# A change to a kernel

A Trainium2 kernel in raw Bass. Each change is traced through the code before it is run; then its result is given, and at the end why.

## The inputs

The reference program's inputs, by name, type and shape:

~~~text
L0_attn_x: float32 [8, 256, 128]
L0_attn_w_qkv: float32 [384, 128]
L0_attn_w_out: float32 [128, 128]
L0_ffn_w_gate_w: float32 [128, 8]
L0_ffn_w_gate_b: float32 [8]
L0_ffn_W1: float32 [8, 128, 32]
L0_ffn_b1: float32 [8, 32]
L0_ffn_W2: float32 [8, 32, 128]
L0_ffn_b2: float32 [8, 128]
L1_attn_w_kv_down: float32 [128, 128]
L1_attn_w_kv_up: float32 [128, 2048]
L1_attn_w_q: float32 [128, 1024]
L1_attn_w_out: float32 [1024, 128]
L1_ffn_w_in: float32 [512, 128]
L1_ffn_w_out: float32 [128, 256]
L1_ffn_w1: float32 [512, 128]
L1_ffn_w2: float32 [8, 128, 256]
L1_ffn_wg: float32 [2, 128]
L1_ffn_we: float32 [8, 128]
L1_ffn_gb: float32 [2]
L1_ffn_eb: float32 [8]
~~~

## The kernel

This version passes the check below. Parts that the changes do not touch are left out, as marked.

~~~python
from contextlib import ExitStack
import concourse.bass as bass
from concourse import mybir
F32 = mybir.dt.float32
F32R = mybir.dt.float32r
BF16 = mybir.dt.bfloat16
ALU = mybir.AluOpType
ACT = mybir.ActivationFunctionType
AX_X = mybir.AxisListType.X
B, S, D = 8, 256, 128
C = S // 128
NT = B * C
LH, LD = 16, 8
E = 8
SUB = 32
K_TOP = S // 2
NH, HD = 16, 64
# ... lines 18 to 22 left out
KV = LH * (LD + 1) * LD
CUTS = dict(down=128, kup=NH * HD, vup=NH * HD, q=NH * HD, out=NP * D, hid=1024, exp=2048, ffn=256)
CHUNK = sum(CUTS.values()) // NT
# ... lines 26 to 28 left out
def build(nc, x_in, wqkv0, wout0, wgate0, bgate0, w1_0, b1_0, w2_0, b2_0, wcut, wgate1, bgate1,
          c_ident, c_identb, c_causal, c_maskneg, c_expand, c_rows, c_sel2, c_desc, out):
    with ExitStack() as ctx:
        def sb(name, shape, dt=F32):
            return ctx.enter_context(nc.sbuf_tensor(name, shape, dt))
        def sem(name):
            return ctx.enter_context(nc.semaphore(name))
        X = sb("X", [128, NT, D])
        wqkv = sb("wqkv", [128, 3 * D])
        wo0 = sb("wo0", [128, D])
        wg0 = sb("wg0", [128, E])
        bg0 = sb("bg0", [128, E])
        w1a = sb("w1a", [128, 2, 128])
        b1a = sb("b1a", [128, 2])
        w2a = sb("w2a", [128, 2, D])
        b2a = sb("b2a", [B * E, D])
        wstage = sb("wstage", [128, 2, CHUNK])
        whi, wlo = (sb(n, [128, NT * CHUNK], F32R) for n in ("whi", "wlo"))
        at, parts = 0, {}
        for name, cols in CUTS.items():
            parts[name] = (whi[:, at:at + cols], wlo[:, at:at + cols])
            at += cols
        whic, wloc = (w[:, :].rearrange("p (k c) -> p k c", k=NT) for w in (whi, wlo))
        (wd_hi, wd_lo), (wk_hi, wk_lo), (wv_hi, wv_lo), (wq_hi, wq_lo) = (parts[n] for n in ("down", "kup", "vup", "q"))
        (wo_hi, wo_lo), (wh_hi, wh_lo), (we_hi, we_lo), (wf_hi, wf_lo) = (parts[n] for n in ("out", "hid", "exp", "ffn"))
        wg1 = sb("wg1", [128, 10])
        bg1 = sb("bg1", [128, 10])
        ident = sb("ident", [128, 128])
        identb = sb("identb", [128, 128], BF16)
        causal = sb("causal", [128, 128])
        maskneg = sb("maskneg", [128, 128], BF16)
# ... lines 60 to 67 stand in the diff
        veps = sb("veps", [128, NT])
        rstd = sb("rstd", [128, NT])
        neghalf = sb("neghalf", [128, NT])
        rstd3 = rstd[:, :, None]
        xn = sb("xn", [128, C, D])
        xT = sb("xT", [128, S])
        oT = sb("oT", [128, S])
        early = sb("early", [128, 2 * C * NH * (HD + 1)])
        mid = sb("mid", [128, 2 * 2 * 512])
# ... lines 77 to 86 stand in the diff
        gate = sb("gate", [128, NT, E])
        ga, gb_, gc, gd = (sb(f"g{i}", [128, NT, E]) for i in range(4))
        gm = sb("gm", [128, NT, 1])
        gs = sb("gs", [128, NT, 1])
        dsum = sb("dsum", [128, C * E])
        route = sb("route", [128, C, B, E])
        rank = [sb(f"rank{i}", [B * E, S]) for i in range(2)]
        top8 = sb("top8", [B * E, 8])
        selb = sb("selb", [B * E, S], BF16)
# ... lines 96 to 111 stand in the diff
        y_hi, y_lo = sb("y_hi", [128, S], F32R), sb("y_lo", [128, S], F32R)
        x3_hi, x3_lo = x2_hi, x2_lo
        prod = early[:, 0:2048].rearrange("p (c e d) -> p c e d", c=C, e=E)
        th = early[:, 2080:3104].rearrange("p (n t) -> p n t", n=4)
        hg = early[:, 3104:4128].rearrange("p (n t) -> p n t", n=4)
        hT_hi, hT_lo = (r[:, :, :, :].rearrange("p (n a) h t -> p n (a h) t", n=2) for r in (kk2, qq2))
        sums = mid[:, :].rearrange("p (c a) -> p c a", c=C)
        acc4 = sums[:, :, 0:512].rearrange("p c (e d) -> p c e d", e=4)
        acc2 = sums[:, :, 512:768].rearrange("p c (e d) -> p c e d", e=2)
        acc1 = sums[:, :, 768:896]
        PS = ctx.enter_context(nc.psum_tensor("PS", [128, 8, 512], F32))
        block = ctx.enter_context(nc.Block())
        names = """ld_x0 ld_x1 ld_x2 ld_x3 ld_w0 ld_w1 ld_st0 ld_st1 ones w_split w_hi out_done
            s1_va s1_rs s3_va s3_rs s3_res nh s1_xn s1_xn1 s1_xT s1_xTs s1_qkv s1_rel s1_exp s1_vs s1_phi s1_kv s1_pre s1_mul
# ... lines 126 to 132 stand in the diff
        s = {n: sem(n) for n in names}
        apart_regs = []
        def wait_apart(eng, *waits):
            values = []
            for _, value in waits:
                if not isinstance(value, int):
                    own = eng.alloc_register(f"apart{len(apart_regs)}")
                    apart_regs.append(own)
                    eng.reg_mov(own, value)
                    value = own
                values.append(value)
            eng.wait_ge(s["ld_x0"], 16)
            for (name, _), value in zip(waits, values):
                eng.wait_ge(s[name], value)
# ... lines 147 to 173 left out
        def tiles(eng, stages):
            pipeline(eng, stages, C, NT, 3, 1, 4)
        def pairs(eng, stages):
            pipeline(eng, stages, NP, NK, 2, 1, LAST_LAG)
# ... lines 178 to 181 left out
        def from_(k, n):
            return not isinstance(k, int) or k >= n
# ... lines 184 to 191 left out
        def mm3(pe, dst, w, m, start=True, stop=True, skip=False):
            pe.matmul(dst, w[0], m[1], start=start, stop=False, skip_group_check=skip)
            pe.matmul(dst, w[1], m[0], start=False, stop=False, skip_group_check=skip)
            return pe.matmul(dst, w[0], m[0], start=False, stop=stop, skip_group_check=skip)
        @block.sync
        def _(sp):
            for n in range(4):
                sp.dma_start(X[:, 4 * n:4 * n + 4, :], x_in[:, 4 * n:4 * n + 4, :]).then_inc(s[f"ld_x{n}"], 16)
                if n == 0:
                    for dst, src in ((ident, c_ident), (wqkv, wqkv0)):
                        sp.dma_start(dst[:], src).then_inc(s["ld_w0"], 16)
            for dst, src in ((causal, c_causal), (wo0, wout0), (wg0, wgate0)):
                sp.dma_start(dst[:], src).then_inc(s["ld_w0"], 16)
            for n in range(2):
# ... lines 206 to 213 stand in the diff
                    sp.dma_start(wstage[:, c, :], wcut[:, C * b + c, :]).then_inc(s[f"ld_st{c}"], 16)
            with sp.Fori(0, B) as b:
                sp.wait_ge(s["f_y"], b + 1)
                sp.dma_start(out[:, b, :, :], X[:, :, :].rearrange("p (b c) d -> p b c d", c=C)[:, b, :, :]).then_inc(s["out_done"], 16)
            sp.wait_ge(s["out_done"], 16 * B)
        Xb = X[:, :, :].rearrange("p (b c) d -> p b c d", c=C)
        gcb = gc[:, :, :].rearrange("p (b c) e -> p b c e", c=C)
        gateb = gate[:, :, :].rearrange("p (b c) e -> p b c e", c=C)
        @block.gpsimd
        def _(pool):
            pool.memset(v9[:, :, LD, :], 1.0)
            pool.memset(ones[:], 1.0).then_inc(s["ones"], 1)
            pool.memset(neghalf[:], -0.5).then_inc(s["nh"], 1)
            pool.wait_ge(s["nh"], 1)
            def root(stage, n, tiles=C):
                pool.wait_ge(s[stage + "_va"], n)
                pool.tensor_tensor(rstd[:, 0:tiles], veps[:, 0:tiles], neghalf[:, 0:tiles], ALU.pow).then_inc(s[stage + "_rs"], 1)
            def key_values(k, c, b):
# ... lines 232 to 237 left out
                slot = kv[:, b % 2, :] if c == 0 else kv[:, 2, :]
                pool.tensor_tensor(slot.rearrange("p (e h d) -> p e h d", e=LD + 1, h=LH),
                                   v9[:, c, :, :][:, :, :, None].broadcast_to([128, LD + 1, LH, LD]),
                                   qk[:, c, D:2 * D].rearrange("p (h d) -> p h d", h=LH)[:, None, :, :].broadcast_to([128, LD + 1, LH, LD]),
                                   ALU.mult).then_inc(s["s1_kv"], 1)
            def cut_low(k, c, b):
                pool.wait_ge(s["w_hi"], k + 1)
                pool.tensor_tensor(wloc[:, k, :], wstage[:, c, :], whic[:, k, :].bitcast(F32), ALU.subtract).then_inc(s["w_split"], 1)
            root("s1", 1, NT)
# ... lines 247 to 254 stand in the diff
                root("s3", b + 1)
# ... lines 256 to 261 stand in the diff
                pool.affine_select(out=blk, in_=blk, compare_op=ALU.is_ge, fill=0.0, base=0,
                                   pattern=[[0, 4], [1, 128]], channel_multiplier=-1).then_inc(s["a_msk"], 1)
            def latents(b):
                pool.tensor_copy(ls_hi[:], lat_hi[:, b, :])
                pool.tensor_copy(ls_lo[:], lat_lo[:, b, :]).then_inc(s["a_ls"], 1)
            def next_latents(k, p, b):
                for seq, g in value_steps(p, b):
                    if g == 0:
                        if from_(seq, 1):
                            wait_apart(pool, ("a_v", NV * seq))
                        latents(seq)
            def root3(k, p, b):
# ... lines 274 to 280 stand in the diff
                    pool.wait_ge(s["f_pr"], 2 * n + 2)
                    pool.tensor_tensor(acc4[:, c], prod[:, c, 0:4, :], prod[:, c, 4:8, :], ALU.add).then_inc(s["f_ad"], 1)
                    pool.wait_ge(s["f_ad"], 2 * n + 1)
                    pool.tensor_tensor(acc2[:, c], acc4[:, c, 0:2, :], acc4[:, c, 2:4, :], ALU.add).then_inc(s["f_ad"], 1)
                    if c == 0 and from_(b, 1):
                        pool.wait_ge(s["f_y"], b)
                    pool.wait_ge(s["f_ad"], 2 * n + 2)
                    pool.tensor_tensor(acc1[:, c], acc2[:, c, 0, :], acc2[:, c, 1, :], ALU.add).then_inc(s["f_s1"], 1)
            add_experts(0)
# ... lines 290 to 292 left out
        def _(act):
            def turned_output(k, c, b):
# ... lines 295 to 297 left out
                act.copy(oT[:, 128 * c:128 * c + 128], PS[:, 6, 128:256]).then_inc(s["s1_oTs"], 1)
            def turned_tokens(k, c, b):
# ... lines 300 to 302 left out
                act.copy(xT[:, 128 * c:128 * c + 128], PS[:, 6, 0:128]).then_inc(s["s1_xTs"], 1)
            def exponentials(k, c, b):
                act.wait_ge(s["s1_qkv"], k + 1)
                act.activation(neg[:], PS[:, 7, 0:2 * D], ACT.Relu, scale=-1.0).then_inc(s["s1_rel"], 1)
                if from_(k, 2):
                    act.wait_ge(s["s1_kv"], k - 1)
                act.copy(v9[:, c, 0:LD, :], PS[:, 7, 2 * D:3 * D].rearrange("p (h e) -> p e h", h=LH)).then_inc(s["s1_vs"], 1)
# ... lines 310 to 312 left out
                act.activation(ex[:, c, :], neg[:], ACT.Exp, scale=-1.0).then_inc(s["s1_exp"], 1)
            def cut_high(k, c, b):
                act.wait_ge(s[f"ld_st{c}"], 16 * (b + 1))
                act.copy(whic[:, k, :], wstage[:, c, :]).then_inc(s["w_hi"], 1)
            act.wait_ge(s["ones"], 1)
            tiles(act, ((4, turned_output), (1, exponentials), (1, cut_high), (0, turned_tokens)))
            def turned1(b, par, _):
# ... lines 320 to 322 left out
                act.copy((xT, oT)[par][:], PS[:, par, 0:S]).then_inc(s["s1_x1s"], 1)
                act.copy(x1T[:, b, :], PS[:, par, 0:S]).then_inc(s["s1_x1s"], 1)
            def logits1(b, par, _):
                act.wait_ge(s["s1_lg"], b + 1)
                act.copy(gateb[:, b, :, :], PS[:, 2 + par, 0:C * E].rearrange("p (c e) -> p c e", c=C)).then_inc(s["s1_lgs"], 1)
            sequences(act, ((0, turned1), (1, logits1)))
            act.wait_ge(s["s2_d"], 1)
            act.activation(gb_[:], ga[:], ACT.Exp).then_inc(s["s2_e"], 1)
            act.wait_ge(s["ld_w1"], 16 * 13)
            act.wait_ge(s["s1_o"], NT)
            def gelu(b, par, _):
                act.wait_ge(s["s3_h"], b + 1)
                for half in range(2):
# ... lines 336 to 341 stand in the diff
            def high_latents(b, par, _):
                act.wait_ge(s["s3_lat"], b + 1)
                act.copy(lat_hi[:, b, :], PS[:, 4, 0:S]).then_inc(s["s3_lhi"], 1)
            short(act, ((2, high_tokens), (3, high_latents)))
            act.wait_ge(s["ones"], 2)
            def high_parts(k, p, b):
                act.wait_ge(s["a_proj"], k + 1)
                if from_(k, 4):
                    act.wait_ge(s["a_st"], k - 3)
                for h in range(2):
                    for half in range(2):
                        last = act.activation(qq2[64 * half:64 * half + 64, p % 4, h, :], PS[64 * h:64 * h + 64, 0, 0:S], ACT.Copy,
                                              scale=float(HD) ** -0.5)
                for h in range(2):
                    last = act.copy(kk2[0:64, p % 4, h, :], PS[64 * h:64 * h + 64, 0, S:2 * S])
# ... lines 357 to 366 stand in the diff
                    act.wait_ge(s["a_y"], k - 1)
                act.activation(pT[:, p % 2, :, 0:384], PS[:, 3:5, 0:384], ACT.Exp).then_inc(s["a_exp"], 1)
            def keep_values(b, g):
                act.wait_ge(s["a_v"], NV * b + g + 1)
                if from_(b, 2):
                    act.wait_ge(s["a_y"], NP * (b - 2) + 2 * (g // 2) + 2)
                h0 = 4 * (g // 2)
                act.copy(v65[:, b % 2, g % 2, h0:h0 + 4, 0:HD],
                         PS[:, 6, 0:S].rearrange("p (h d) -> p h d", h=4)).then_inc(s["a_vs"], 1)
# ... lines 376 to 378 left out
            def turned3(k, p, b):
                if p == NP - 1:
# ... lines 381 to 383 left out
                    act.copy(xT[:], PS[:, 6, 0:S]).then_inc(s["a3_xs"], 1)
                    act.copy(x3_hi[:, b, :], PS[:, 6, 0:S]).then_inc(s["a3_hi"], 1)
            def logits3(k, p, b):
                if p == NP - 1:
                    act.wait_ge(s["a3_lg"], b + 1)
                    lg = PS[:, 6, 0:C * 10].rearrange("p (c e) -> p c e", c=C)
                    act.copy(gateb[:, b, :, :], lg[:, :, 2:10])
                    act.copy(gcb[:, b, :, 0:2], lg[:, :, 0:2]).then_inc(s["a3_lgs"], 1)
            pairs(act, ((0, high_parts), (2, maxima), (0, next_values), (9, turned3), (10, logits3), (3, exps)))
            def gated(b, par):
# ... lines 394 to 400 left out
                act.copy(hT_hi[:, par], hg).then_inc(s["f_ghi"], 1)
# ... lines 402 to 411 left out
        def _(v):
            def moments_all(n, x_ready):
                for k in range(NT):
# ... lines 415 to 419 left out
                for k in range(NT):
# ... lines 421 to 423 left out
                v.tensor_scalar(veps[:], mv[:, :, 1], LN_EPS, None, ALU.add).then_inc(s["s1_va"], 1)
                v.wait_ge(s["s1_rs"], n)
            def moments(b, link, start, stage):
# ... lines 427 to 432 left out
                v.tensor_scalar(veps[:, 0:C], mv[:, 0:C, 1], LN_EPS, None, ALU.add).then_inc(s[stage + "_va"], 1)
# ... lines 434 to 448 left out
                    v.wait_ge(s["s1_xT"], k - 1)
                v.tensor_scalar(xn[:, c, :], X[:, k, :], mv[:, k, 0:1], rstd3[:, k, :],
                                ALU.subtract, ALU.mult).then_inc(s["s1_xn"], 1)
            def features(k, c, b):
                if from_(k, 2):
                    v.wait_ge(s["s1_kv"], k - 1)
                    v.wait_ge(s["s1_mul"], k - 1)
                v.wait_ge(s["s1_exp"], k + 1)
                v.scalar_tensor_tensor(out=qk[:, c, :], in0=PS[:, 7, 0:2 * D], scalar=0.0,
# ... lines 458 to 469 stand in the diff
                v.wait_ge(s["s1_red"], 3 * k + 2)
                v.reciprocal(den0[:], den0[:]).then_inc(s["s1_red"], 1)
                v.wait_ge(s["s1_red"], 3 * k + 3)
                if from_(k, 2):
                    v.wait_ge(s["s1_oT"], k - 1)
                v.tensor_tensor(o0[:, c, :].rearrange("p (h e) -> p e h", h=LH),
                                nd[:, 0:LH * LD].rearrange("p (e h) -> p e h", e=LD),
                                den0[:][:, None, :].broadcast_to([128, LD, LH]), ALU.mult).then_inc(s["s1_o"], 1)
            def residual1(k, c, b):
                v.wait_ge(s["s1_pr"], k + 1)
                v.wait_ge(s["s1_exp"], upto(k + 4, NT))
                v.tensor_tensor(X[:, k, :], X[:, k, :], PS[:, 7, 3 * D:4 * D], ALU.add).then_inc(s["s1_res"], 1)
            tiles(v, ((0, apply1), (3, times_queries), (3, sums), (1, features), (3, attention), (4, residual1)))
            v.wait_ge(s["s1_res"], NT)
# ... lines 484 to 495 left out
            v.wait_ge(s["ld_w1"], 16 * 13)
            wideE = [128, NT, E]
            def over(t):
                return t[:].broadcast_to(wideE)
            descb = desc[:, None, :].broadcast_to(wideE)
            def first_max(link, vals, onehot, scratch):
                link(v.tensor_reduce(gm[:], vals, AX_X, ALU.max))
                link(v.tensor_tensor(scratch, vals, over(gm), ALU.is_equal))
                link(v.tensor_tensor(scratch, scratch, descb, ALU.mult))
                link(v.tensor_reduce(gs[:], scratch, AX_X, ALU.max))
                link(v.tensor_tensor(onehot, scratch, over(gs), ALU.is_equal))
            link(v.tensor_tensor(gate[:], gate[:], bg0[:, None, :].broadcast_to(wideE), ALU.add))
            link(v.tensor_reduce(gm[:], gate[:], AX_X, ALU.max))
            v.tensor_tensor(ga[:], gate[:], over(gm), ALU.subtract).then_inc(s["s2_d"], 1)
            v.wait_ge(s["s2_e"], 1)
            link(v.tensor_reduce(gs[:], gb_[:], AX_X, ALU.add))
# ... lines 512 to 514 left out
            link(v.scalar_tensor_tensor(out=gc[:], in0=gb_[:], scalar=-2.0, in1=gate[:], op0=ALU.mult, op1=ALU.add))
            first_max(link, gc[:], gd[:], ga[:])
            link(v.tensor_tensor(gb_[:], gb_[:], gd[:], ALU.add))
            link(v.tensor_tensor(gate[:], gate[:], gb_[:], ALU.mult))
            link(v.tensor_reduce(dsum[:], gate[:].rearrange("p (b c) e -> p (c e) b", c=C), AX_X, ALU.add))
            link(v.tensor_scalar(dsum[:], dsum[:], EPS, None, ALU.add))
            link(v.reciprocal(dsum[:], dsum[:]))
            link(v.tensor_tensor(route[:], gate[:].rearrange("p (b c) e -> p c b e", c=C),
                                 dsum[:].rearrange("p (c e) -> p c e", c=C)[:, :, None, :].broadcast_to([128, C, B, E]), ALU.mult))
            v.tensor_scalar(route[:], route[:], float(B), None, ALU.mult).then_inc(s["s2_rt"], 1)
            v.wait_ge(s["s2_rT"], 1)
            v.wait_ge(s["s1_x1s"], 2 * B)
            link(v.tensor_copy(rank[0][:], PS[0:B * E, 0, 0:S]))
# ... lines 528 to 538 left out
            def residual_s3(b, par, _):
                v.wait_ge(s["s3_o"], b + 1)
                v.tensor_tensor(Xb[:, b, :, :], Xb[:, b, :, :], PS[:, 2, 0:S].rearrange("p (c d) -> p c d", c=C), ALU.add).then_inc(s["s3_res"], 1)
# ... lines 542 to 548 left out
                normalised(b, "s3", b + 1).then_inc(s["s3_xn"], 1)
            def low_tokens(b, par, _):
                v.wait_ge(s["s3_hi"], b + 1)
                v.tensor_tensor(x2_lo[:, b, :], PS[:, 3, 0:S], x2_hi[:, b, :].bitcast(F32), ALU.subtract).then_inc(s["s3_lo"], 1)
            def low_latents(b, par, _):
                v.wait_ge(s["s3_lhi"], b + 1)
                v.tensor_tensor(lat_lo[:, b, :], PS[:, 4, 0:S], lat_hi[:, b, :].bitcast(F32), ALU.subtract).then_inc(s["s3_llo"], 1)
            short(v, ((0, choose), (2, apply_s3), (1, residual_s3), (1, moments_s3), (2, low_tokens), (3, low_latents)))
            def low_parts(k, p, b):
                v.wait_ge(s["a_hi"], k + 1)
# ... lines 559 to 573 stand in the diff
                    v.wait_ge(s["a_yT"], k - 1)
                y = PS[:, 5, 0:C * 2 * (HD + 1)].rearrange("p (c h d) -> p c h d", c=C, h=2)
                v.reciprocal(rden[:, p % 2], y[:, :, :, HD:HD + 1]).then_inc(s["a_rec"], 1)
                v.wait_ge(s["a_rec"], k + 1)
                v.tensor_tensor(yn[:, p % 2], y[:, :, :, 0:HD], rden[:, p % 2].broadcast_to([128, C, 2, HD]),
                                ALU.mult).then_inc(s["a_yn"], 1)
            def turned_y(k, p, b):
                v.wait_ge(s["a_yT"], k + 1)
                if from_(k, 1):
                    v.wait_ge(s["a_o"], k)
                ps = PS[:, 6, S:2 * S]
                v.tensor_copy(y_hi[:], ps).then_inc(s["a_yhi"], 1)
                v.wait_ge(s["a_yhi"], k + 1)
                v.tensor_tensor(y_lo[:], ps, y_hi[:].bitcast(F32), ALU.subtract).then_inc(s["a_ylo"], 1)
# ... lines 588 to 591 left out
            def residual(k, p, b):
                if p == NP - 1:
                    v.wait_ge(s["a_to"], b + 1)
                    v.tensor_tensor(Xb[:, b, :, :], Xb[:, b, :, :], PS[:, 7, S:2 * S].rearrange("p (c d) -> p c d", c=C), ALU.add).then_inc(s["a_x"], 1)
# ... lines 596 to 607 left out
            pairs(v, ((5, turned_y), (6, output), (0, low_parts), (1, row_max), (9, low3), (4, normalise), (6, residual), (7, norm3), (8, apply3)))
            a_ps, b_ps = (PS[:, 2 * n:2 * n + 2, :].rearrange("p n (m t) -> p (n m) t", m=2) for n in range(2))
            def hidden(b, par):
                v.wait_ge(s["f_th"], b + 1)
                v.scalar_tensor_tensor(out=th, in0=th, scalar=1.0, in1=a_ps, op0=ALU.add, op1=ALU.mult).then_inc(s["f_th2"], 1)
# ... lines 613 to 626 left out
            link(v.tensor_tensor(gc[:, :, 0:2], gc[:, :, 0:2], bg1[:, None, 0:2].broadcast_to([128, NT, 2]), ALU.add))
            link(v.tensor_tensor(gate[:], gate[:], bg1[:, None, 2:10].broadcast_to(wideE), ALU.add))
            link(v.tensor_reduce(gm[:], gc[:, :, 0:2], AX_X, ALU.max))
            link(v.memset(ga[:], 0.0))
            v.tensor_tensor(ga[:, :, 0:2], gc[:, :, 0:2], gm[:].broadcast_to([128, NT, 2]), ALU.subtract).then_inc(s["s5g_d"], 1)
            v.wait_ge(s["s5g_e"], 1)
            g01 = gb_[:, :, 0:2]
            link(v.tensor_reduce(gs[:], g01, AX_X, ALU.add))
            link(v.reciprocal(gs[:], gs[:]))
            link(v.tensor_tensor(gc[:, :, 2:4], g01, gs[:].broadcast_to([128, NT, 2]), ALU.mult))
            link(v.tensor_reduce(gm[:], gc[:, :, 2:4], AX_X, ALU.max))
            link(v.tensor_tensor(gc[:, :, 4:5], gc[:, :, 2:3], gc[:, :, 3:4], ALU.is_ge))
            link(v.tensor_scalar(gc[:, :, 5:6], gc[:, :, 4:5], -1.0, 1.0, ALU.mult, ALU.add))
            ing = gd[:].rearrange("p n (g e) -> p n g e", g=2)
            link(v.tensor_copy(ing, gc[:, :, 4:6][:, :, :, None].broadcast_to([128, NT, 2, 4])))
            gview = gate[:].rearrange("p n (g e) -> p n g e", g=2)
            link(v.tensor_reduce(gc[:, :, 6:8], gview, AX_X, ALU.max))
            link(v.tensor_tensor(ga[:].rearrange("p n (g e) -> p n g e", g=2), gview,
                                 gc[:, :, 6:8][:, :, :, None].broadcast_to([128, NT, 2, 4]), ALU.subtract))
# ... lines 646 to 649 left out
            link(v.tensor_reduce(gs[:], gd[:], AX_X, ALU.add))
# ... lines 651 to 654 left out
            link(v.scalar_tensor_tensor(out=gc[:], in0=gb_[:], scalar=-2.0, in1=gate[:], op0=ALU.mult, op1=ALU.add))
            first_max(link, gc[:], gd[:], ga[:])
            link(v.tensor_tensor(gb_[:], gb_[:], gd[:], ALU.add))
            link(v.tensor_tensor(gate[:], gate[:], gb_[:], ALU.mult))
            def weigh(b, c, n):
# ... lines 660 to 663 left out
                v.tensor_tensor(prod[:, c, 4 * n:4 * n + 4, :], PS[:, EXPERT_BANKS[2 * c + n], :].rearrange("p (m d) -> p m d", m=4),
                                gateb[:, b, c, 4 * n:4 * n + 4][:, :, None].broadcast_to([128, 4, D]), ALU.mult).then_inc(s["f_pr"], 1)
            def final(b):
                v.wait_ge(s["f_s1"], C * b + C)
                v.wait_ge(s["f_sh"], b + 1)
                v.tensor_tensor(Xb[:, b, :, :], Xb[:, b, :, :], PS[:, 6, 0:S].rearrange("p (c d) -> p c d", c=C), ALU.add).then_inc(s["f_r1"], 1)
                v.wait_ge(s["f_r1"], b + 1)
                v.tensor_tensor(Xb[:, b, :, :], Xb[:, b, :, :], acc1, ALU.add).then_inc(s["f_y"], 1)
# ... lines 672 to 691 left out
        def _(pe):
# ... lines 693 to 696 left out
            def turn_output(k, c, b):
                pe.wait_ge(s["s1_o"], k + 1)
                pe.wait_ge(s["s1_xTs"], upto(k + 4, NT))
# ... lines 700 to 702 left out
            def turn_tokens(k, c, b):
# ... lines 704 to 709 left out
            def project1(k, c, b):
# ... lines 711 to 715 left out
                pe.matmul(PS[:, 7, 0:3 * D], xT[:, 128 * c:128 * c + 128], wqkv[:], start=True, stop=True).then_inc(s["s1_qkv"], 1)
            def project_output(k, c, b):
                pe.wait_ge(s["s1_oTs"], k + 1)
                pe.wait_ge(s["s1_phi"], upto(k + 3, NT))
                if from_(k, 1):
                    pe.wait_ge(s["s1_res"], k)
                pe.matmul(PS[:, 7, 3 * D:4 * D], oT[:, 128 * c:128 * c + 128], wo0[:], start=True, stop=True).then_inc(s["s1_pr"], 1)
            def states(k, c, b):
                pe.wait_ge(s["s1_kv"], k + 1)
                if from_(k, 2):
                    pe.wait_ge(s["s1_mul"], k - 1)
                for g in range(3):
                    w, dst = slice(3 * D * g, 3 * D * g + 3 * D), PS[:, 3 * c + g, 0:3 * D]
# ... lines 729 to 740 stand in the diff
                    pe.wait_ge(s["s1_x1s"], 2 * b - 2)
                for c in range(C):
                    last = pe.transpose(PS[:, par, 128 * c:128 * c + 128], (xn, o0)[par][:, c, :], ident[:])
                last.then_inc(s["s1_x1T"], 1)
            def logits1(b, par, _):
                pe.wait_ge(s["s1_x1s"], 2 * b + 1)
                if from_(b, 2):
                    pe.wait_ge(s["s1_lgs"], b - 1)
                for c in range(C):
                    last = pe.matmul(PS[:, 2 + par, E * c:E * c + E], (xT, oT)[par][:, 128 * c:128 * c + 128], wg0[:], start=True, stop=True)
                last.then_inc(s["s1_lg"], 1)
            sequences(pe, ((0, turn1), (1, logits1)))
            def hidden0(b, par, _):
                if from_(b, 2):
                    pe.wait_ge(s["s3_g"], b - 1)
                for half in range(2):
                    last = pe.matmul(PS[:, 4 + par, S * half:S * half + S], w1a[:, half, :], x1T[:, b, :], start=True, stop=True)
                last.then_inc(s["s3_h"], 1)
            pe.wait_ge(s["ld_w1"], 16 * 13)
            sequences(pe, ((0, hidden0),))
            pe.wait_ge(s["s2_rt"], 1)
# ... lines 762 to 768 stand in the diff
                if from_(b, 2):
                    pe.wait_ge(s["s3_hm"], b - 1)
                for half in range(2):
                    last = pe.matmul(PS[:, par, S * half:S * half + S], expand[:, b, 128 * half:128 * half + 128], selb[:], start=True, stop=True)
                last.then_inc(s["s3_m"], 1)
            def outputs0(b, par, _):
                pe.wait_ge(s["s3_hm"], b + 1)
                if from_(b, 1):
                    pe.wait_ge(s["s3_res"], b)
                for c in range(C):
# ... lines 779 to 781 left out
                    last = pe.matmul(PS[:, 2, t], self32[:, t], b2b[:, b, :], start=False, stop=True)
# ... lines 783 to 795 left out
            def turn_max(k, p, b):
                if from_(k, 2):
                    pe.wait_ge(s["a_exp"], k - 1)
                elif k == 1:
                    pe.wait_ge(s["a_cs"], 1)
                pe.wait_ge(s["a_max"], k + 1)
                for c in range(C):
                    last = pe.transpose(PS[0:2, 3 + c, 384:512], negm[:, p % 2, c, :], ident[:])
                last.then_inc(s["a_c"], 1)
            def turn_y(k, p, b):
                pe.wait_ge(s["a_yn"], k + 1)
# ... lines 807 to 814 left out
                last.then_inc(s["a_yT"], 1)
            def project(k, p, b):
                if from_(k, 1):
                    pe.wait_ge(s["a_lo"], k)
                w = slice(128 * p, 128 * p + 128)
                mm3(pe, PS[:, 0, 0:S], (wq_hi[:, w], wq_lo[:, w]), (x2_hi[:, b, :], x2_lo[:, b, :]))
                mm3(pe, PS[:, 0, S:2 * S], (wk_hi[:, w], wk_lo[:, w]), (lat_hi[:, b, :], lat_lo[:, b, :])).then_inc(s["a_proj"], 1)
            def attend(k, p, b):
                pe.wait_ge(s["a_msk"], k + 1)
                pe.wait_ge(s["a_vs"], NV * (b + 1))
                if from_(k, 1):
                    pe.wait_ge(s["a_yn"], k)
                for c in range(C):
                    for h in range(2):
                        dst = PS[:, 5, 65 * (2 * c + h):65 * (2 * c + h) + 65]
                        for kt in range(c + 1):
                            last = pe.matmul(dst, pT[:, p % 2, h, 128 * (c + kt):128 * (c + kt) + 128],
                                             v65[:, b % 2, kt, 2 * p + h, :], start=(kt == 0), stop=(kt == c))
                last.then_inc(s["a_y"], 1)
            def scores(k, p, b):
                pe.wait_ge(s["a_lo"], k + 1)
# ... lines 836 to 847 stand in the diff
                t, w = slice(128 * (g % 2), 128 * (g % 2) + 128), slice(S * (g // 2), S * (g // 2) + S)
                mm3(pe, PS[:, 6, 0:S], (ls_hi[:, t], ls_lo[:, t]), (wv_hi[:, w], wv_lo[:, w])).then_inc(s["a_v"], 1)
            def next_values(k, p, b, first=False):
                steps = value_steps(p, b)
                if not steps or first != (steps[0][1] == 0):
                    return
                for i, (seq, g) in enumerate(steps):
                    if i == 0 and from_(k, 5):
                        pe.wait_ge(s["a_ylo"], k - 4)
                    elif from_(k, 1) or i:
                        pe.wait_ge(s["a_vs"], made(k) + i)
                    values(seq, g)
            def first_values(k, p, b):
                next_values(k, p, b, first=True)
            def scores_t(k, p, b):
# ... lines 863 to 874 stand in the diff
                pe.wait_ge(s["a_ylo"], k + 1)
                if p == 0 and from_(b, 1):
                    pe.wait_ge(s["a_x"], b)
                w = slice(128 * p, 128 * p + 128)
                mm3(pe, PS[:, 7, 0:S], (wo_hi[:, w], wo_lo[:, w]), (y_hi[:], y_lo[:]),
                    start=(p == 0), stop=(p == NP - 1), skip=True).then_inc(s["a_o"], 1)
            def turn_output(k, p, b):
                if p == NP - 1:
                    pe.wait_ge(s["a_ot"], b + 1)
# ... lines 884 to 886 left out
            def turn3(k, p, b):
                if p == NP - 1:
                    pe.wait_ge(s["a3_xn"], b + 1)
                    pe.wait_ge(s["a_vs"], made(k + 10))
                    pe.wait_ge(s["a_ylo"], upto(k + 5, NK))
                    transposes(6, xn, "a3_xT")
            def logits3(k, p, b):
                if p == NP - 1:
# ... lines 895 to 897 left out
                    pe.wait_ge(s["a_ylo"], upto(k + 6, NK))
                    for c in range(C):
                        last = pe.matmul(PS[:, 6, 10 * c:10 * c + 10], xT[:, 128 * c:128 * c + 128], wg1[:], start=True, stop=True)
                    last.then_inc(s["a3_lg"], 1)
            pairs(pe, ((0, project), (5, turn_y), (1, scores), (2, turn_max), (0, next_values), (4, attend), (0, first_values), (9, turn3),
                       (10, logits3), (6, turn_output), (3, scores_t), (5, add_output)))
# ... lines 904 to 946 left out
_INS = ["x", "wqkv0", "wout0", "wgate0", "bgate0", "w1_0", "b1_0", "w2_0", "b2_0", "wcut", "wgate1", "bgate1",
        "c_ident", "c_identb", "c_causal", "c_maskneg", "c_expand", "c_rows", "c_sel2", "c_desc"]
def kernel(**inputs):
    import ml_dtypes
    import numpy as np
    import concourse.bacc as _bacc
    from concourse.bass_utils import run_bass_kernel_spmd as _run
    i = {k: np.asarray(a) for k, a in inputs.items()}
    HDIM = NH * HD
    p = np.arange(128)
    j = np.arange(128)
    a = {
        "x": i["L0_attn_x"].reshape(NT, 128, D).transpose(1, 0, 2),
        "wqkv0": i["L0_attn_w_qkv"].T, "wout0": i["L0_attn_w_out"].T,
        "wgate0": i["L0_ffn_w_gate_w"], "bgate0": np.broadcast_to(i["L0_ffn_w_gate_b"], (128, E)),
        "w1_0": i["L0_ffn_W1"].reshape(2, 4, D, SUB).transpose(2, 0, 1, 3).reshape(128, 2, 128),
        "b1_0": i["L0_ffn_b1"].reshape(2, 128).T,
        "w2_0": i["L0_ffn_W2"].reshape(2, 128, D).transpose(1, 0, 2),
        "b2_0": np.broadcast_to(i["L0_ffn_b2"], (B, E, D)).reshape(B * E, D),
        "wcut": np.concatenate([
            i["L1_attn_w_kv_down"], i["L1_attn_w_kv_up"][:, :HDIM], i["L1_attn_w_kv_up"][:, HDIM:], i["L1_attn_w_q"],
            i["L1_attn_w_out"].reshape(NP, 128, D).transpose(1, 0, 2).reshape(128, NP * D),
            i["L1_ffn_w_in"].T, i["L1_ffn_w1"].T,
            i["L1_ffn_w2"].transpose(2, 0, 1).reshape(2, 128, E, D).transpose(1, 0, 2, 3).reshape(128, 2 * E * D),
            i["L1_ffn_w_out"].T.reshape(2, 128, D).transpose(1, 0, 2).reshape(128, 2 * D)], axis=1).reshape(128, NT, CHUNK),
        "wgate1": np.concatenate([i["L1_ffn_wg"], i["L1_ffn_we"]]).T,
        "bgate1": np.broadcast_to(np.concatenate([i["L1_ffn_gb"], i["L1_ffn_eb"]]), (128, 10)),
        "c_ident": np.eye(128, dtype=np.float32),
        "c_identb": np.eye(128, dtype=ml_dtypes.bfloat16),
        "c_causal": (j[None, :] >= p[:, None]).astype(np.float32),
# ... lines 977 to 983 stand in the diff
    arrays, args = {}, []
    for name in _INS:
        arr = np.ascontiguousarray(a[name])
        arrays[f"in_{name}"] = arr
        args.append(nc.dram_tensor(f"in_{name}", arr.shape, mybir.dt.from_np(arr.dtype), kind="ExternalInput").ap())
    args.append(nc.dram_tensor("out_0", (128, B, C, D), F32, kind="ExternalOutput").ap())
    build(nc, *args)
    r = _run(nc, [arrays], core_ids=[0])
    return r.results[0]["out_0"].transpose(1, 2, 0, 3).reshape(B, S, D)
~~~

## The check

Each version is built for the chip and then run in the instruction-level simulator with its race detector on. The run must end, and the outputs must be finite and agree with the reference within bounds. A version can fail by a data race, a semaphore race, a deadlock, NaN or inf, wrong values, a read of memory that it has not written, or a refusal by the build. The simulator fills memory that was never written with NaN and refuses most reads of bytes that still belong to an earlier tile. The race detector takes semaphore waits and drains, with what follows from them, as order. Queue order serves between TensorE's matmuls and transposes, except in the row-tile case below; on another engine it does not order a compute instruction's write after an earlier compute instruction's read, whatever the distance. It also counts as data races, when nothing orders them, two engines on one PSUM bank and 32-partition quadrant, reads included; two matmuls from different row tiles of one tiling mode into one bank and quadrant; and two Pool instructions in which different Q7 cores both read or both write the same 16 partitions, the cores being counted from each operand's start partition. A wait on an engine's compute instruction covers its earlier compute instructions. Most reads of SBUF or PSUM bytes last written under another tensor's name are refused, padding included.

## Change 1, to the kernel above

~~~diff
--- before.py
+++ after.py
@@ -60,8 +60,7 @@
         ones = sb("ones", [128, 128])
         expand = sb("expand", [B * E, B, 2 * 128], BF16)
         rows = sb("rows", [B * E, B])
-        sel2 = sb("sel2", [2, 2, 128])
-        sel2r = sb("sel2r", [2, 2, 128], F32R)
+        sel2 = sb("sel2", [66, 2, 1])
         desc = sb("desc", [128, E])
         stats = sb("stats", [128, NT, 6])
         mv = sb("mv", [128, NT, 2])
@@ -77,10 +76,10 @@
         kv = early[:, 0:3 * KV].rearrange("p (n a) -> p n a", n=3)
         qk = early[:, 3 * KV:3 * KV + C * 2 * D].rearrange("p (c a) -> p c a", c=C)
         nd = early[:, 3 * KV + C * 2 * D:3 * KV + C * 2 * D + KV // LD]
-        v9 = sb("v9", [128, C, LD + 1, LH])
+        mul = mid[:, 0:KV]
+        ex = mid[:, KV:KV + C * 2 * D].rearrange("p (c a) -> p c a", c=C)
+        v9 = mid[:, KV + C * 2 * D:KV + C * 2 * D + C * (LD + 1) * LH].rearrange("p (c e h) -> p c e h", c=C, e=LD + 1)
         neg = sb("neg", [128, 2 * D])
-        ex = sb("ex", [128, C, 2 * D])
-        mul = sb("mul", [128, KV])
         den0 = sb("den0", [128, LH])
         o0 = sb("o0", [128, C, D])
         x1T = mid[:, :].rearrange("p (b t) -> p b t", b=B)
@@ -96,16 +95,16 @@
         self32 = sb("self32", [B * E, S])
         hs = early[:, 0:B * 2 * S].rearrange("p (b n t) -> p b n t", b=B, n=2)
         hm = mid[:, 0:4 * S].rearrange("p (r n t) -> p r n t", r=2, n=2)
-        b2b = mul[0:B * E, 0:B * D].rearrange("p (b d) -> p b d", b=B)
+        b2b = mid[0:B * E, 4 * S:4 * S + B * D].rearrange("p (b d) -> p b d", b=B)
         x2_hi, x2_lo = sb("x2_hi", [128, B, S], F32R), sb("x2_lo", [128, B, S], F32R)
         lat_hi, lat_lo = sb("lat_hi", [128, B, S], F32R), sb("lat_lo", [128, B, S], F32R)
         ls_hi, ls_lo = sb("ls_hi", [128, S], F32R), sb("ls_lo", [128, S], F32R)
         kk2 = sb("kk2", [128, 4, 2, S], F32R)
         qq2 = sb("qq2", [128, 4, 2, S], F32R)
-        ql = sb("ql", [64, 4, 2, S], F32R)
+        k1 = sb("k1", [66, 4, 2, S], F32R)
+        ql = sb("ql", [66, 4, 2, S], F32R)
         v65 = early[:, :].rearrange("p (n c h d) -> p n c h d", n=2, c=C, h=NH)
         negm = sb("negm", [128, 2, C, 2])
-        negc = sb("negc", [2, 2, 384], F32R)
         pT = mid[:, :].rearrange("p (n h t) -> p n h t", n=2, h=2)
         rden = sb("rden", [128, 2, C, 2, 1])
         yn = sb("yn", [128, 2, C, 2, HD])
@@ -126,7 +125,7 @@
             s1_red s1_o s1_oT s1_oTs s1_pr s1_res s1_x1T s1_x1s s1_lg s1_lgs s1_vec
             s2_vec s2_d s2_e s2_rt s2_rT s2_rTs s2_sel
             s3_b2 s3_h s3_g s3_m s3_hm s3_o s3_xn s3_xT s3_hi s3_lo s3_lat s3_lhi s3_llo s3_vec
-            a_proj a_hi a_lo a_s a_max a_c a_cs a_st a_exp a_msk a_y a_rec a_yn a_yT a_yhi a_ylo
+            a_proj a_rows a_hi a_k1 a_lo a_s a_max a_c a_cs a_st a_exp a_msk a_y a_rec a_yn a_yT a_yhi a_ylo
             a_o a_ot a_to a_x a_ls a_v a_vs a3_va a3_rs a3_vec a3_xn a3_xT a3_hi a3_xs a3_lo a3_lg a3_lgs
             s5g_vec s5g_d s5g_e s5g_e2
             f_ha f_hb f_th f_th2 f_g f_ghi f_glo f_sh f_ex f_pr f_ad f_s1 f_y f_r1""".split()
@@ -206,8 +205,9 @@
                 sp.dma_start(wstage[:, n, :], wcut[:, n, :]).then_inc(s[f"ld_st{n}"], 16)
             for dst, src in ((bg0, bgate0), (w1a, w1_0), (b1a, b1_0), (w2a, w2_0), (b2a, b2_0),
                              (expand, c_expand), (rows, c_rows), (identb, c_identb), (maskneg, c_maskneg),
-                             (sel2, c_sel2), (desc, c_desc), (wg1, wgate1), (bg1, bgate1)):
+                             (desc, c_desc), (wg1, wgate1), (bg1, bgate1)):
                 sp.dma_start(dst[:], src).then_inc(s["ld_w1"], 16)
+            sp.dma_start(sel2[64:66], c_sel2).then_inc(s["ld_w1"], 16)
             with sp.Fori(1, B) as b:
                 for c in range(C):
                     sp.wait_ge(s["w_split"], C * b + (c - 1))
@@ -247,8 +247,7 @@
             tiles(pool, ((1, key_values), (1, cut_low)))
             root("s1", 2, NT)
             pool.wait_ge(s["ld_w1"], 16 * 13)
-            pool.tensor_copy(sel2r[:], sel2[:]).then_inc(s["w_split"], 1)
-            pool.wait_ge(s["s1_red"], 3 * NT)
+            pool.wait_ge(s["s3_h"], B)
             pool.tensor_tensor(b2b, b2a[:, None, :].broadcast_to([B * E, B, D]), rows[:, :, None].broadcast_to([B * E, B, D]),
                                ALU.mult).then_inc(s["s3_b2"], 1)
             def root_s3(b, par, _):
@@ -256,6 +255,9 @@
             short(pool, ((1, root_s3),))
             pool.wait_ge(s["s3_hm"], B)
             pool.memset(v65[:, :, :, :, HD:HD + 1], 1.0).then_inc(s["ones"], 1)
+            def high_keys(k, p, b):
+                wait_apart(pool, ("a_hi", k + 1), *((("a_st", k - 3),) if from_(k, 4) else ()))
+                pool.tensor_copy(k1[0:64, p % 4, :, :], kk2[0:64, p % 4, :, :]).then_inc(s["a_k1"], 1)
             def causal_zeros(k, p, b):
                 wait_apart(pool, ("a_exp", k + 1))
                 blk = pT[:, p % 2, :, :].rearrange("s h (b t) -> s (h b) t", t=256)[:, :, 0:128]
@@ -274,7 +276,7 @@
                 if p == NP - 1:
                     root("a3", b + 1)
             pool.wait_ge(s["s3_llo"], B)
-            pairs(pool, ((0, next_latents), (3, causal_zeros), (7, root3)))
+            pairs(pool, ((0, next_latents), (3, causal_zeros), (0, high_keys), (7, root3)))
             def add_experts(b):
                 for c in range(C):
                     n = C * b + c
@@ -336,6 +338,7 @@
                     last = act.activation(hs[:, b, half, :], PS[:, 4 + par, S * half:S * half + S], ACT.Gelu, bias=b1a[:, half:half + 1])
                 last.then_inc(s["s3_g"], 1)
             sequences(act, ((0, gelu),))
+            act.copy(k1[64:66], sel2[64:66][:, None, :, :].broadcast_to([2, 4, 2, S])).then_inc(s["a_rows"], 1)
             def high_tokens(b, par, _):
                 act.wait_ge(s["s3_xT"], b + 1)
                 act.copy(x2_hi[:, b, :], PS[:, 3, 0:S]).then_inc(s["s3_hi"], 1)
@@ -357,10 +360,11 @@
                 last.then_inc(s["a_hi"], 1)
             def maxima(k, p, b):
                 act.wait_ge(s["a_c"], k + 1)
-                if from_(k, 2):
-                    act.wait_ge(s["a_st"], k - 1)
-                act.copy(negc[:, p % 2, 0:256].rearrange("h (c t) -> h c t", c=C), PS[0:2, 3:5, 384:512])
-                act.copy(negc[:, p % 2, 256:384], PS[0:2, 4, 384:512]).then_inc(s["a_cs"], 1)
+                if from_(k, 4):
+                    act.wait_ge(s["a_st"], k - 3)
+                for h in range(2):
+                    last = act.copy(ql[64:66, p % 4, h, :].rearrange("p (c t) -> p c t", c=C), PS[0:2, 3:5, 384:512])
+                last.then_inc(s["a_cs"], 1)
             def exps(k, p, b):
                 act.wait_ge(s["a_st"], k + 1)
                 if from_(k, 2):
@@ -458,12 +462,12 @@
                                        in1=ex[:, c, :], op0=ALU.max, op1=ALU.add).then_inc(s["s1_phi"], 1)
             def times_queries(k, c, b):
                 v.wait_ge(s["s1_pre"], k + 1)
-                v.tensor_tensor(mul[:].rearrange("p (g e a) -> p g e a", g=3, e=3),
+                v.tensor_tensor(mul.rearrange("p (g e a) -> p g e a", g=3, e=3),
                                 PS[:, 3 * c:3 * c + 3, 0:3 * D].rearrange("p g (e a) -> p g e a", e=3),
                                 qk[:, c, 0:D][:, None, None, :].broadcast_to([128, 3, 3, D]), ALU.mult).then_inc(s["s1_mul"], 1)
             def sums(k, c, b):
                 v.wait_ge(s["s1_mul"], k + 1)
-                v.tensor_reduce(nd, mul[:].rearrange("p (n d) -> p n d", d=LD), AX_X, ALU.add).then_inc(s["s1_red"], 1)
+                v.tensor_reduce(nd, mul.rearrange("p (n d) -> p n d", d=LD), AX_X, ALU.add).then_inc(s["s1_red"], 1)
             def attention(k, c, b):
                 v.wait_ge(s["s1_red"], 3 * k + 1)
                 v.tensor_scalar(den0[:], nd[:, LH * LD:LH * LD + LH], EPS, None, ALU.max).then_inc(s["s1_red"], 1)
@@ -559,15 +563,15 @@
                 for h in range(2):
                     ps = PS[64 * h:64 * h + 64, 0, :]
                     v.tensor_tensor(kk2[64:128, p % 4, h, :], ps[:, S:2 * S], kk2[0:64, p % 4, h, :].bitcast(F32), ALU.subtract)
-                    last = v.scalar_tensor_tensor(out=ql[:, p % 4, h, :], in0=ps[:, 0:S], scalar=float(HD) ** -0.5,
+                    last = v.scalar_tensor_tensor(out=ql[0:64, p % 4, h, :], in0=ps[:, 0:S], scalar=float(HD) ** -0.5,
                                                   in1=qq2[0:64, p % 4, h, :].bitcast(F32), op0=ALU.mult, op1=ALU.subtract)
                 last.then_inc(s["a_lo"], 1)
             def row_max(k, p, b):
                 v.wait_ge(s["a_s"], k + 1)
                 if from_(k, 2):
                     v.wait_ge(s["a_c"], k - 1)
-                v.tensor_reduce(negm[:, p % 2, 0, :], PS[:, 1:3, 0:128], AX_X, ALU.max, negate=True)
-                v.tensor_reduce(negm[:, p % 2, 1, :], PS[:, 1:3, 128:384], AX_X, ALU.max, negate=True).then_inc(s["a_max"], 1)
+                v.tensor_reduce(negm[:, p % 2, 0, :], PS[:, 1:3, 256:384], AX_X, ALU.max, negate=True)
+                v.tensor_reduce(negm[:, p % 2, 1, :], PS[:, 1:3, 0:256], AX_X, ALU.max, negate=True).then_inc(s["a_max"], 1)
             def normalise(k, p, b):
                 v.wait_ge(s["a_y"], k + 1)
                 if from_(k, 2):
@@ -729,12 +733,19 @@
                     if c == 0:
                         last = pe.matmul(dst, causal[:], kv[:, b % 2, w], start=True, stop=True)
                     else:
-                        pe.matmul(dst, causal[:], kv[:, 2, w], start=True, stop=False)
-                        last = pe.matmul(dst, ones[:], kv[:, b % 2, w], start=False, stop=True)
+                        last = pe.matmul(dst, causal[:], kv[:, 2, w], start=False, stop=True, skip_group_check=True)
                 last.then_inc(s["s1_pre"], 1)
+            def carry(k, c, b):
+                if c == 1:
+                    pe.wait_ge(s["s1_kv"], k)
+                    if from_(k, 2):
+                        pe.wait_ge(s["s1_mul"], k - 1)
+                    for g in range(3):
+                        pe.matmul(PS[:, 3 * c + g, 0:3 * D], ones[:], kv[:, b % 2, 3 * D * g:3 * D * g + 3 * D],
+                                  start=True, stop=False, skip_group_check=True)
             pe.wait_ge(s["ld_w0"], 16 * 5)
             pe.wait_ge(s["ones"], 1)
-            tiles(pe, ((4, turn_output), (4, project_output), (1, project1), (2, states), (0, turn_tokens)))
+            tiles(pe, ((4, turn_output), (4, project_output), (1, project1), (2, states), (0, turn_tokens), (1, carry)))
             def turn1(b, par, _):
                 pe.wait_ge(s["s1_xn1"], b + 1)
                 if from_(b, 2):
@@ -762,7 +773,8 @@
             for c in range(C):
                 last = pe.transpose(PS[0:B * E, 0, 128 * c:128 * c + 128], route[:, c, :, :].rearrange("p b e -> p (b e)"), ident[:])
             last.then_inc(s["s2_rT"], 1)
-            pe.wait_ge(s["w_split"], NT + 1)
+            pe.wait_ge(s["w_split"], NT)
+            pe.wait_ge(s["a_rows"], 1)
             pe.wait_ge(s["s3_b2"], 1)
             pe.wait_ge(s["s2_sel"], 1)
             def spread(b, par, _):
@@ -836,12 +848,12 @@
                 if from_(k, 1):
                     pe.wait_ge(s["a_max"], k)
                 for h in range(2):
-                    for c in range(C):
-                        pe.matmul(PS[:, 1 + h, 128 * c:128 + 256 * c],
-                                  qq2[:, p % 4, h, 128 * c:128 * c + 128], kk2[:, p % 4, h, 0:128 * c + 128],
-                                  start=True, stop=False, skip_group_check=True)
-                        last = pe.matmul(PS[:, 1 + h, 256 * c:256 * c + 128], identb[:], maskneg[:], start=False, stop=True,
-                                         skip_group_check=True)
+                    pe.matmul(PS[:, 1 + h, 0:256], qq2[:, p % 4, h, 128:256], kk2[:, p % 4, h, :],
+                              start=True, stop=False, skip_group_check=True)
+                    pe.matmul(PS[:, 1 + h, 256:384], qq2[:, p % 4, h, 0:128], kk2[:, p % 4, h, 0:128],
+                              start=False, stop=False, skip_group_check=True)
+                    last = pe.matmul(PS[:, 1 + h, 128:384].rearrange("p (c t) -> p c t", c=C), identb[:],
+                                     maskneg[:, None, :].broadcast_to([128, C, 128]), start=False, stop=True, skip_group_check=True)
                 last.then_inc(s["a_s"], 1)
             def values(b, g):
                 pe.wait_ge(s["a_ls"], b + 1)
@@ -863,12 +875,12 @@
                 pe.wait_ge(s["a_cs"], upto(k + 2, NK))
                 if from_(k, 1):
                     pe.wait_ge(s["a_exp"], k)
+                pe.wait_ge(s["a_k1"], k + 1)
                 for h in range(2):
-                    pe.matmul(PS[:, 3 + h, 0:384], sel2r[:, h, :], negc[:, p % 2, :], start=True, stop=False, skip_group_check=True)
                     for c in range(C):
                         t, kt = slice(128 * c, S), slice(128 * c, 128 * c + 128)
                         dst = PS[:, 3 + h, 256 * c:256 + 128 * c]
-                        pe.matmul(dst, kk2[0:64, p % 4, h, kt], ql[:, p % 4, h, t], start=False, stop=False, skip_group_check=True)
+                        pe.matmul(dst, k1[:, p % 4, h, kt], ql[:, p % 4, h, t], start=(c == 0), stop=False, skip_group_check=True)
                         last = pe.matmul(dst, kk2[:, p % 4, h, kt], qq2[:, p % 4, h, t], start=False, stop=True, skip_group_check=True)
                 last.then_inc(s["a_st"], 1)
             def add_output(k, p, b):
@@ -977,7 +989,7 @@
         "c_maskneg": np.where(j[None, :] > p[:, None], -1e30, 0.0).astype(ml_dtypes.bfloat16),
         "c_expand": np.array([[[r == E * b + h // SUB for h in range(E * SUB)] for b in range(B)] for r in range(B * E)]).astype(ml_dtypes.bfloat16),
         "c_rows": (np.arange(B * E)[:, None] // E == np.arange(B)).astype(np.float32),
-        "c_sel2": np.broadcast_to(np.eye(2, dtype=np.float32)[:, :, None], (2, 2, 128)),
+        "c_sel2": np.eye(2, dtype=np.float32)[:, :, None],
         "c_desc": np.broadcast_to(np.arange(E, 0, -1, dtype=np.float32), (128, E)),
     }
     nc = _bacc.Bacc("TRN2", target_bir_lowering=False, num_devices=1)
~~~

### Trace

1. Hunks in order.
 - `sel2` becomes [66,2,1]; `sel2r` goes.
 - `mul`, `ex`, `v9` become views of `mid`.
 - `b2b` moves to `mid[0:64, 1024:2048]`.
 - `k1` [66,4,2,256] is new, `ql` grows to 66 rows, `negc` goes.
 - Semaphores `a_rows` and `a_k1` are new.
 - The `sel2` load becomes a separate DMA.
 - Pool drops the `sel2r` copy and waits `s3_h` instead of `s1_red`; `high_keys` is added.
 - ACT fills `k1[64:66]`; `maxima` writes `ql[64:66]`.
 - DVE: `mul` views, `ql[0:64]`, swapped `row_max` columns.
 - PE: new `carry` (banks 3 to 5), changed `w_split`/`a_rows` waits, new `scores` layout (banks 1, 2), `scores_t` with `k1` (banks 3, 4).
 - Host: `c_sel2` is (2,2,1).

2. Load count. The list now holds 5 + 4 + 3 = 12 transfers, plus `sp.dma_start(sel2[64:66], c_sel2)`, so 13. All printed waits are `16 * 13`, the full total. Destination [2,2,1] matches the source. The SBUF sum shrinks: about 12.9 KB per partition leaves and 8 KB arrives. Closed.

3. `w_split`. Is the lost increment still awaited? `cut_low` gives NT = 16 and PE now waits `NT`. SP's waits `C*b + (c-1)` stay below that. The old +1 guarded `sel2r`, which is gone. Closed on the printed lines.

4. Views of `mid` (2048 columns). KV = 16·9·8 = 1152. `mul` is 0:1152, `ex` 1152:1664, `v9` 1664:1952. All fit and are disjoint. `mul[:]` became `mul` in both printed uses; the other names are indexed as before.

5. `x1T` now overlaps these views. Can ACT's `act.copy(x1T[:, b, :], ...)` hit bytes still in use? It follows PE's `turn1`, which waits `s1_xn1`, which DVE raises after `v.wait_ge(s["s1_res"], NT)`. The last `sums` read of `mul` was awaited through `s1_red` in `attention`. `ex` is read by `features`, which `s1_phi` signals, and `project_output` waits `upto(k+3, NT)` of it. `v9` is read by `key_values`, signalled by `s1_kv`, which `states` awaits for every k. The wait inside `turned1` itself is in left-out lines, but copying PSUM bank `par` there already needed the transpose. Closed through `s1_res`.

6. `b2b` at columns 1024:2048 covers `x1T` for b = 4..7. Its write follows `pool.wait_ge(s["s3_h"], B)`, so all eight `hidden0` pairs have read `x1T`. `hm` is 0:1024, disjoint. PE reads `b2b` in `outputs0` after `s3_b2`. `pT` overwrites it only in `exps`, after `a_st`; the Trainium skill's tensor-engine page states that matmuls start and complete in program order, so those reads are over. Could the new wait deadlock? PE runs all of `hidden0` before it waits `s3_b2`, and `gelu` waits only `s3_h`. Pool's second `root("s1", 2, NT)`, which DVE needs, precedes the wait. Closed.

7. `carry`, lag 1, for odd k. First: k = 1 waits `s1_kv >= 1` (chunk 0's product) and writes banks 3, 4, 5 with `start=True`. k = 3 also waits `s1_mul >= 2`, so `times_queries(1)`, the last reader of those banks, is done. Last: k = 15 waits `s1_kv >= 15`, `s1_mul >= 14`. One tick later `states(k)` adds causal @ kv[2] with `start=False`. Between them PE issues `turn_tokens`' predecessors, `turn_output` (bank 6), `project_output` and `project1` (bank 7).
 Correction on order: `turn_tokens(t)` precedes `carry(t-1)` in the tick; its copied result is bank 6 (`PS[:, 6, 0:128]`). No start flag touches banks 3 to 5 between, so the bits stay set and the sum accumulates.

8. Does `carry` lock the pipeline? In PE tick k+1 it needs `times_queries(k-2)`, DVE tick k+1, which needs `states(k-2)`, PE tick k. It needs `key_values(k-1)`, whose chain is `features(k-1)`, `exponentials(k-1)`, `project1(k-1)`, PE tick k. All are earlier. Reuse of `kv[b%2]` is guarded in left-out lines of `key_values`. A guard on chunk 1's `s1_pre` for b-2, required already by the old `ones` read in `states`, also covers the earlier-issued `carry`. No fault shows.

9. `k1[64:66]`: source [2,1,2,1] broadcast to [2,4,2,256], output the same shape, start partition 64. ACT has already waited `ld_w1`. Row 64 is 1 for h = 0, row 65 is 1 for h = 1. PE waits `a_rows` before the attention loop. ACT reaches the copy after `gelu`, and PE has issued `hidden0` by then. Closed.

10. `high_keys(k)` waits `a_hi >= k+1`, and from k = 4 `a_st >= k-3`, meaning `scores_t(k-4)` has left slot p%4 (NP = 8, so slots continue across sequences). k = 4 waits 1; k = 127 would wait 124 if NK = 128. Does ACT overwrite `kk2[0:64]` under Pool's read? `high_parts(k+4)` waits `a_st >= k+1`, and `scores_t(k)` waited `a_k1 >= k+1`. Closed transitively. Pool operands both start at partition 0, so core ranges match.

11. Pool order: tick t has `causal_zeros(t-3)` before `high_keys(t)`. `causal_zeros(t-3)` needs `exps(t-3)`, thus `scores_t(t-3)` and `high_keys(t-3)`, issued three ticks earlier. No cycle. The `wait_apart` calls take more registers; whether those are released is in lines left out, a residual doubt about the build.

12. `maxima(k)`: two ACT copies from PS[0:2, 3:5, 384:512] to `ql[64:66, p%4, h, :]`, [2,2,128] each way. Reuse: `a_st >= k-3`, right for four slots. DVE writes only rows 0:64. Row 64+h carries head h's negated maximum for both c. `scores_t` waits `a_cs >= upto(k+2, NK)`, so the rows exist and ACT is off banks 3 and 4. The old stricter `a_st` wait is implied anyway by ACT's earlier `exps`.

13. `scores_t`: K = 66 gives khi·qlow plus 1·negmax of head h, since the other selector row is 0. `start=(c == 0)` writes 0:256 and clears the bank's bits; for c = 1, dst 256:384 finds them clear, overwrites, then the `kk2` matmul adds. This rests on the PSUM page's rule that `first_mm` clears the whole 2 KiB bank of the written quadrants. All matmuls start at row 0; no second row tile. Operands are F32R and written as F32R.

14. `scores`: columns 0:256 are queries 128:256 over keys 0:256; 256:384 are queries 0:128 over keys 0:128. The mask covers 128:384 as two blocks, exactly the two diagonal blocks, with matching [128,2,128] shapes. `row_max` takes 256:384 for c = 0 and 0:256 for c = 1. Consistent; the second matmul overwrites cleared bits.

15. No fault follows from the printed lines. The riskiest new access is `states(k)` accumulating onto `carry` across a tick, closed by banks 3 to 5 having no other start and by the `s1_mul >= k-1` wait. Remaining doubt is register use and unseen uses of the moved names. The forecast is a pass.

Verdict before the run: it passes the check (chance of passing: 85 in 100).

### Result

The version passed the check.

## Why change 1 passed

A near version failed with a data race:

~~~text
RaceCondition: Serialization hazard (Pool instruction with Q7 core 4 reading SBUF partitions 64-79 then Pool instruction with Q7 core 0 reading SBUF partitions 64-79): the earlier instruction is Pool instruction #42 and engine Pool is only synchronized with Pool instructions through #40 when the current instruction issues; two Q7 cores both reading, or both writing, the same 16 SBUF partitions at the same time can corrupt data and hang the Pool engine (seen on trn2 hardware). Make the Pool engine wait for the earlier instruction's completion before it issues the current one.
Earlier instruction:
[cut]
~~~

From that version to this one:

~~~diff
--- before.py
+++ after.py
@@ -126,5 +126,5 @@
             s2_vec s2_d s2_e s2_rt s2_rT s2_rTs s2_sel
             s3_b2 s3_h s3_g s3_m s3_hm s3_o s3_xn s3_xT s3_hi s3_lo s3_lat s3_lhi s3_llo s3_vec
-            a_proj a_hi a_k1 a_lo a_s a_max a_c a_cs a_st a_exp a_msk a_y a_rec a_yn a_yT a_yhi a_ylo
+            a_proj a_rows a_hi a_k1 a_lo a_s a_max a_c a_cs a_st a_exp a_msk a_y a_rec a_yn a_yT a_yhi a_ylo
             a_o a_ot a_to a_x a_ls a_v a_vs a3_va a3_rs a3_vec a3_xn a3_xT a3_hi a3_xs a3_lo a3_lg a3_lgs
             s5g_vec s5g_d s5g_e s5g_e2
@@ -248,5 +248,4 @@
             root("s1", 2, NT)
             pool.wait_ge(s["ld_w1"], 16 * 13)
-            pool.tensor_copy(k1[64:66], sel2[64:66][:, None, :, :].broadcast_to([2, 4, 2, S])).then_inc(s["w_split"], 1)
             pool.wait_ge(s["s3_h"], B)
             pool.tensor_tensor(b2b, b2a[:, None, :].broadcast_to([B * E, B, D]), rows[:, :, None].broadcast_to([B * E, B, D]),
@@ -340,4 +339,5 @@
                 last.then_inc(s["s3_g"], 1)
             sequences(act, ((0, gelu),))
+            act.copy(k1[64:66], sel2[64:66][:, None, :, :].broadcast_to([2, 4, 2, S])).then_inc(s["a_rows"], 1)
             def high_tokens(b, par, _):
                 act.wait_ge(s["s3_xT"], b + 1)
@@ -774,5 +774,6 @@
                 last = pe.transpose(PS[0:B * E, 0, 128 * c:128 * c + 128], route[:, c, :, :].rearrange("p b e -> p (b e)"), ident[:])
             last.then_inc(s["s2_rT"], 1)
-            pe.wait_ge(s["w_split"], NT + 1)
+            pe.wait_ge(s["w_split"], NT)
+            pe.wait_ge(s["a_rows"], 1)
             pe.wait_ge(s["s3_b2"], 1)
             pe.wait_ge(s["s2_sel"], 1)
~~~

In a Pool compute instruction the Q7 cores are counted from each operand's start partition (settled fact). Two unordered Pool instructions may not have different cores read the same 16 partitions (the check and the message).

The easiest place to break this is filling rows 64 and 65 of `k1`. In the near version Pool ran `pool.tensor_copy(k1[64:66], sel2[64:66]...)`, so its core 0 read partitions 64-79. A Pool instruction from partition 0 over 128 partitions uses core 4 there. The earlier one is likely the `ALU.pow` of `root("s1", 2, NT)`: the message does not name it in the lines kept. The wait between them, `ld_w1`, is on DMAs and says nothing of Pool's completion; the message has Pool synchronized only through #40.

Here the rows are written by `act.copy(k1[64:66], ...).then_inc(s["a_rows"], 1)`. ScalarE has no Q7 cores, and ACT has already waited `ld_w1`. PE takes `pe.wait_ge(s["a_rows"], 1)` in place of the extra `w_split` count. The other new Pool copy, `k1[0:64, ...]` from `kk2[0:64, ...]`, starts at partition 0. The old kernel's `sel2r` copy also started at 0, so core 0 kept partitions 0-15 there.

On a chip. No chip run of this version is shown, and a pass in the simulator leaves that open.

The trace in hindsight. The forecast was right. Step 9 follows the ACT fill of `k1[64:66]` and step 10 checks the Pool core ranges of `high_keys`; neither says that the same fill on Pool would break, and step 15 names `carry` instead.

Step 6 is false: "`pT` overwrites it only in `exps`"; `causal_zeros` also writes `pT` by `affine_select`, but after `a_exp`.

Step 10 supposes a wrong NK in "k = 127 would wait 124 if NK = 128"; eight pairs times eight sequences give 64, so the last is k = 63, waiting 60.

Steps 5, 8 and 11 rested partly on left-out lines. For this check, the pass settles the `kv` reuse guard, the register doubt and unseen uses of the moved names.

To carry over. When a constant moves to a nonzero start partition, check which engine fills it: on Pool, recount the Q7 cores from that start against nearby Pool operands starting at 0, and look for a wait or an explicit drain that shows Pool's own completion, since a wait on DMAs issued without waiting for Pool, like `ld_w1` here, does not supply it.
